# A change to a kernel

A Trainium2 kernel in Tile. Each change is traced through the code before it is run; then its result is given, and at the end why.

## The inputs

From the reference program:

~~~python
kernel_name = 'mk_adaln_d1_jaxref_r4_a8c630'
_drawn_inputs = setup_inputs
def setup_inputs(seed: int=0):
    np.random.seed(seed)
    _w = jnp.asarray
    def _L0_attn_setup():
        import jax, jax.numpy as jnp
        import numpy as np
        B, S, DIM = (2, 512, 256)
        H, DH = (16, 64)
        WIN = 128
        key = jax.random.key(seed)
        k1, k2, k3 = jax.random.split(key, 3)
        x = jax.random.normal(k1, (B, S, DIM), dtype=jnp.float32)
        Wqkv = jax.random.normal(k2, (DIM, 3 * H * DH), dtype=jnp.float32) * DIM ** (-0.5)
        Wout = jax.random.normal(k3, (H * DH, DIM), dtype=jnp.float32) * (H * DH) ** (-0.5)
        return {'x': x, 'Wqkv': Wqkv, 'Wout': Wout}
    _L0_attn_in = _L0_attn_setup()
    def _L0_ffn_setup():
        import math
        import jax, jax.numpy as jnp
        import numpy as np
        B, L, D, FF, E, K = (4, 512, 256, 1024, 8, 2)
        CAPACITY_FACTOR = 1.25
        T = B * L
        CAP = math.ceil(CAPACITY_FACTOR * T * K / E)
        key = jax.random.key(seed)
        ks = jax.random.split(key, 7)
        return {'h': jax.random.normal(ks[0], (B, L, D), dtype=jnp.float32), 'gate_w': 0.02 * jax.random.normal(ks[1], (E, D), dtype=jnp.float32), 'gate_b': jnp.zeros((E,), dtype=jnp.float32), 'W1': 0.02 * jax.random.normal(ks[2], (E, D, FF), dtype=jnp.float32), 'b1': jnp.zeros((E, FF), dtype=jnp.float32), 'W2': 0.02 * jax.random.normal(ks[3], (E, FF, D), dtype=jnp.float32), 'b2': jnp.zeros((E, D), dtype=jnp.float32)}
    _L0_ffn_in = _L0_ffn_setup()
    _L0_c = _w((lambda *s: np.random.randn(*s).astype(np.float32) * 0.05)(2, 256))
    _L0_wmod = _w((lambda *s: np.random.randn(*s).astype(np.float32) * 0.05)(256, 6 * 256) * 256 ** (-0.5))
    _d = {'L0_attn_x': _L0_attn_in['x'], 'L0_attn_Wqkv': _L0_attn_in['Wqkv'], 'L0_attn_Wout': _L0_attn_in['Wout'], 'L0_ffn_gate_w': _L0_ffn_in['gate_w'], 'L0_ffn_gate_b': _L0_ffn_in['gate_b'], 'L0_ffn_W1': _L0_ffn_in['W1'], 'L0_ffn_b1': _L0_ffn_in['b1'], 'L0_ffn_W2': _L0_ffn_in['W2'], 'L0_ffn_b2': _L0_ffn_in['b2'], 'L0_c': _L0_c, 'L0_wmod': _L0_wmod}
    _x0 = _d['L0_attn_x']
    _d['L0_attn_x'] = jax.random.normal(jax.random.fold_in(jax.random.key(seed), 1), (2, 2048, 256), dtype=_x0.dtype)
    del _x0
    return _d
def setup_inputs(seed=0):
    import zlib
    import numpy as np
    out = dict(_drawn_inputs(seed))
    spreads = {'L0_ffn_gate_b': (0.0, 0.8), 'L0_ffn_b1': (0.0, 0.8), 'L0_ffn_b2': (0.0, 0.8)}
    factors = {'L0_ffn_gate_w': 5.811, 'L0_ffn_W1': 7.522, 'L0_ffn_W2': 6.024}
    for name, (base, spread) in spreads.items():
        noise = np.random.default_rng([zlib.crc32(name.encode()), seed]).standard_normal(out[name].shape)
        drawn = base * np.exp(spread * noise) if base else spread * noise
        out[name] = jnp.asarray(drawn.astype(out[name].dtype))
    for name, factor in factors.items():
        out[name] = (out[name] * factor).astype(out[name].dtype)
    return out
~~~

## The kernel

This version passes the check below. Parts that the changes do not touch are left out, as marked.

~~~python
from contextlib import ExitStack
import concourse.bass as bass
import concourse.tile as tile
from concourse import mybir
from concourse._compat import with_exitstack
from concourse.masks import make_identity
FP = mybir.dt.float32
FR = mybir.dt.float32r
I32 = mybir.dt.int32
AF = mybir.ActivationFunctionType
ALU = mybir.AluOpType
AX = mybir.AxisListType
PSUM = bass.MemoryType.PSUM
DRAM = bass.MemoryType.DRAM
P = 128
EPS = 1e-5
MASKED = -1e30
LOG_TINY = -87.33654
BIG = 3.0e38
@with_exitstack
def adaln_block_kernel(
    ctx: ExitStack,
# ... lines 23 to 29 left out
    b1: bass.AP,
    w2: bass.AP,
    b2: bass.AP,
    c: bass.AP,
    wmod: bass.AP,
    out: bass.AP,
):
    nc = tc.nc
    B, S, D = x.shape
    DH = 64
    H = wqkv.shape[1] // 3 // DH
    HD = H * DH
    E, _, FF = w1.shape
    CAP = 640
    KC = 2
    BUF = KC * CAP
    NSLOT = E * BUF
    T = B * S
    NT = T // P
    ND = D // P
    NP = H // 2
    NF = FF // P
    NB = BUF // P
    SBT = 2
    NG = NT // SBT
    GPB = S // P // SBT
    TS = SBT * P
    EARLY = (4 * P, 4 * P)
    WIDE = 6
    QSCALE = DH ** -0.5
    ROW = D + 2 + B * E
    TOK = D
    WGT = D + 2
    xf = x.rearrange("b s d -> (b s) d")
    of = out.rearrange("b s d -> (b s) d")
    dram = ctx.enter_context(tc.tile_pool(name="dram", bufs=1, space=DRAM))
    xbuf = dram.tile([NSLOT, ROW], FP, name="xbuf", tag="xbuf")
    const = ctx.enter_context(tc.tile_pool(name="const", bufs=1))
    bigw = ctx.enter_context(tc.tile_pool(name="bigw", bufs=1))
    stage = ctx.enter_context(tc.tile_pool(name="stage", bufs=2))
    ring = {}
    def bank(name, shape=(P, 512)):
        return ring["pool"].tile(list(shape), FP, tag="ring", name=name, bufs=ring["bufs"])
    ident = const.tile([P, P], FP, name="ident")
    gbr = const.tile([P, B, D], FP, name="gbr")
    rowd = dram.tile([B, 4, D], FP, name="rowd", tag="rowd")
    b1T = const.tile([P, E * NF], FP, name="b1T")
    tri = const.tile([P, P], FP, name="tri")
    ones = const.tile([P, P], FP, name="ones")
    gwT = const.tile([P, ND, E], FP, name="gwT")
    gbias = const.tile([P, E], FP, name="gbias")
    rev = const.tile([P, E], FP, name="rev")
    pref = const.tile([P, NT + 1, KC, E], FP, name="pref")
    tokid = const.tile([P, NT], I32, name="tokid")
    shift = const.tile([P, 2], FP, name="shift")
    fill = const.tile([P, E], I32, name="fill")
    eps = const.tile([P, SBT], FP, name="eps")
    mhalf = const.tile([P, SBT], FP, name="mhalf")
    xp = ctx.enter_context(tc.tile_pool(name="xp", bufs=3))
    cl = ctx.enter_context(tc.tile_pool(name="close", bufs=2))
    small = ctx.enter_context(tc.tile_pool(name="small", bufs=3))
    rows = {}
    def load_rows(b):
        rows["at"] = cl.tile([P, 3, D], FP, tag="rows", name=f"rows_{b}", bufs=1)
        nc.sync.dma_start(
            out=rows["at"].rearrange("p i d -> p (i d)"),
            in_=rowd[b : b + 1, 0:3, :].rearrange("a i d -> a (i d)").to_broadcast([P, 3 * D]),
        )
    def load(src, shape, name, pool=stage, tag="raw"):
        raw = pool.tile(shape, FP, tag=tag, name=f"raw_{name}")
        nc.sync.dma_start(out=raw, in_=src)
        return raw
    def upper(hi, raw, scale=None):
        return nc.scalar.copy(hi, raw) if scale is None else nc.scalar.mul(hi, raw, scale)
    def lower(hi, lo, raw, scale=None, eng=nc.vector):
        if scale is None:
            return eng.tensor_tensor(lo, raw, hi, ALU.subtract)
        return eng.scalar_tensor_tensor(lo, raw, scale, hi, ALU.mult, ALU.subtract)
    def split(hi, lo, raw):
        return upper(hi, raw), lower(hi, lo, raw)
    class Expert:
        def __init__(self, e):
            self.e, self.w, self.raws, self.pieces = e, None, {}, self.steps()
        def parts(self):
            if self.w is None:
                tag = ("big", "odd")[self.e % 2]
                self.w = bigw.tile(
                    [P, 2, ND * FF + NF * D], FR, tag=tag, name=f"we_{self.e}", bufs=1
                )
            return (
                self.w[:, :, 0 : ND * FF].rearrange("p a (k f) -> p a k f", k=ND),
                self.w[:, :, ND * FF :].rearrange("p a (k d) -> p a k d", k=NF),
            )
        def get(self, i):
            e, s = self.e, slice(i % 2 * FF // 2, (i % 2 + 1) * FF // 2)
            if i < 2:
                src, shape = w1[e, :, s].rearrange("(k p) f -> p k f", p=P), [P, ND, FF // 2]
            else:
                src, shape = w2[e, s, :].rearrange("(k p) d -> p k d", p=P), [P, NF // 2, D]
            self.raws[i] = load(src, shape, f"w_{e}_{i}")
        def use(self, i, eng):
            wa, wb = self.parts()
            if i < 2:
                s = slice(i * FF // 2, (i + 1) * FF // 2)
                hi, lo = wa[:, 0, :, s], wa[:, 1, :, s]
            else:
                s = slice((i - 2) * NF // 2, (i - 1) * NF // 2)
                hi, lo = wb[:, 0, s, :], wb[:, 1, s, :]
            raw = self.raws.pop(i)
            parts = upper(hi, raw), lower(hi, lo, raw, eng=eng)
            for part in parts:
                if self.e > 1:
                    tc.keep_in_program_order(part)
        def steps(self):
            for i in range(2):
                self.get(i)
            yield
            for i in range(4):
                self.use(i, nc.gpsimd if self.e == 1 else nc.vector)
                if i < 2:
                    self.get(i + 2)
                yield
    attn = ExitStack()
    aw = attn.enter_context(tc.tile_pool(name="attn_w", bufs=1))
    wq = bigw.tile([P, 2, ND, 3 * HD], FR, tag="big", name="wq")
    wo = aw.tile([P, 2, NP, D], FR, name="wo")
    after = aw.tile([P, P], FP, name="after")
    within = aw.tile([P, P], I32, name="within")
    kr = bigw.tile([P, 2, NP, 2 * SBT, P], FR, tag="odd", name="kr")
    cols = aw.tile([P, 2, ND, B], FP, name="cols")
    def load_x(g):
        xg = xp.tile([P, SBT, D], FP, tag="x", name=f"x_{g}")
        nc.sync.dma_start(
            out=xg, in_=xf[g * TS : (g + 1) * TS, :].rearrange("(t p) d -> p t d", p=P)
        )
        return xg
    wk = attn.enter_context(tc.tile_pool(name="work", bufs=2, reuse_waits="tile"))
    wl = attn.enter_context(tc.tile_pool(name="work_late", bufs=2, reuse_waits="tile"))
    psa = attn.enter_context(tc.tile_pool(name="psa", bufs=2, space=PSUM, reuse_waits="tile"))
    ring.update(pool=psa, bufs=6)
    def norm_stats(src, name):
        mv = small.tile([P, SBT, 2], FP, tag="mv", name=f"mv_{name}")
        for t in range(SBT):
            st = small.tile([P, 6], FP, tag="st", name=f"st_{name}_{t}")
            nc.vector.bn_stats(st, src[:, t, :])
            nc.vector.bn_aggr(mv[:, t, :], st)
        ve = small.tile([P, SBT], FP, tag="ve", name=f"ve_{name}")
        nc.gpsimd.tensor_tensor(ve, mv[:, :, 1], eps, ALU.add)
        rs = small.tile([P, SBT], FP, tag="rs", name=f"rs_{name}")
        nc.gpsimd.tensor_tensor(rs, ve, mhalf, ALU.pow)
        return mv, rs
    def passes(out_, pairs, start=True, stop=True, **kw):
        last = len(pairs) - 1
        for n, ((ah, al), (bh, bl)) in enumerate(pairs):
            for i, (a, b) in enumerate(((ah, bh), (ah, bl), (al, bh))):
                nc.tensor.matmul(
                    out=out_, lhsT=a, rhs=b,
                    start=start and n == 0 and i == 0,
                    stop=stop and n == last and i == 2, **kw,
                )
    qs, vs, xs, hs = {}, {}, {}, {}
    def keep_warm(n):
        tp = bank("idle")
        for i in range(n):
            nc.tensor.transpose(tp[:, i % 4 * P : (i % 4 + 1) * P], ident, ident)
    def norm(g):
# ... lines 196 to 199 left out
        z = wk.tile([P, SBT, D], FP, tag="t2", name=f"z_{g}")
# ... lines 201 to 213 left out
        hT = wk.tile([P, ND, TS], FP, tag="t2", name=f"hT_{g}")
# ... lines 215 to 221 left out
        hh = wk.tile([P, ND, TS], FR, tag="hh", name=f"hh_{g}")
        hl = wk.tile([P, ND, TS], FR, tag="hl", name=f"hl_{g}")
        if g:
            yield
            nc.scalar.copy(hh, hT)
            yield
        else:
            for k in range(ND):
                nc.scalar.copy(hh[:, k, :], hT[:, k, :])
            yield
        nc.vector.tensor_tensor(hl, hT, hh, ALU.subtract)
        hs[g] = (hh, hl)
        yield
    def project_qk(g, p2, i):
        hh, hl = hs[g]
        slot = (g % 2) * SBT
        pq = bank(f"pq_{g}_{p2}_{i}")
        for j in range(2):
            f = slice(i * HD + (2 * p2 + j) * P, i * HD + (2 * p2 + j + 1) * P)
            passes(
                pq[:, j * TS : (j + 1) * TS],
                [
                    ((wq[:, 0, k, f], wq[:, 1, k, f]), (hh[:, k, :], hl[:, k, :]))
                    for k in range(ND)
                ],
            )
        if i == 0:
            qh = wk.tile([P, 2, TS], FR, tag="qh", name=f"qh_{g}_{p2}", bufs=3)
            ql = wk.tile([P, 2, TS], FR, tag="ql", name=f"ql_{g}_{p2}", bufs=3)
            qs[g, p2] = (qh, ql)
            src, dh, dl = pq.rearrange("p (j t) -> p j t", j=2), qh, ql
        else:
            src = pq.rearrange("p (j t n) -> p j t n", j=2, t=SBT)
            dh, dl = (kr[:, n, 2 * p2 : 2 * p2 + 2, slot : slot + SBT, :] for n in range(2))
        return dh, dl, src
    def part(dh, dl, src):
        nc.scalar.copy(dh, src)
        nc.vector.tensor_tensor(dl, src, dh, ALU.subtract)
    def project_v(g, t, hf):
        hh, hl = hs[g]
        pv = bank(f"pv_{g}_{t}_{hf}")
        f = slice(2 * HD + hf * 512, 2 * HD + (hf + 1) * 512)
        passes(
            pv,
            [
                (
                    (hh[:, k, t * P : (t + 1) * P], hl[:, k, t * P : (t + 1) * P]),
                    (wq[:, 0, k, f], wq[:, 1, k, f]),
                )
# ... lines 271 to 273 left out
        v = wl.tile([P, 512], FP, tag=f"v{t}{hf}", name=f"v_{g}_{t}_{hf}", bufs=1 + (t or hf))
# ... lines 275 to 282 left out
    first = norm(0)
    start = ExitStack()
    sp = start.enter_context(tc.tile_pool(name="setup", bufs=1))
    cr = sp.tile([B * ND, P], FP, name="cr")
# ... lines 287 to 289 left out
    def load_mod(m):
        wms[m] = sp.tile([P, ND, 2 * D], FP, tag="wm", name=f"wm_{m}")
        nc.sync.dma_start(
            out=wms[m],
            in_=wmod.rearrange("(k p) f -> p k f", p=P)[:, :, 2 * m * D : (2 * m + 2) * D],
        )
    load_mod(0)
    def columns(n):
        i, j = divmod(n, 3)
        return slice(j * HD + i * HD // 2, j * HD + (i + 1) * HD // 2)
    def weights(n):
        raw = load(
            wqkv[:, columns(n)].rearrange("(k p) f -> p k f", p=P), [P, ND, HD // 2], f"wq{n}",
            *((sp, "wm") if n == 2 else ()),
        )
        hi, lo = (wq[:, m, :, columns(n)] for m in range(2))
        scale = None if n % 3 else QSCALE
        yield
        upper(hi, raw, scale)
        yield
        lower(hi, lo, raw, scale)
    def weights_out(i):
        s = slice(i * NP // 2, (i + 1) * NP // 2)
        raw = load(
            wout[i * HD // 2 : (i + 1) * HD // 2, :].rearrange("(k p) d -> p k d", p=P),
            [P, NP // 2, D], f"wo{i}",
        )
        hi, lo = (wo[:, m, s, :] for m in range(2))
        yield
        upper(hi, raw)
        yield
        lower(hi, lo, raw, eng=nc.gpsimd)
    parts_ = [weights(n) for n in range(6)] + [weights_out(i) for i in range(2)]
    def high(n):
        next(parts_[n])
    def low(n):
        next(parts_[n], None)
        if n != 2 and n < 6:
            next(parts_[n + (3 if n < 2 else 2)])
    for n in range(2):
        next(parts_[n])
    xs[1] = load_x(1)
    gw = sp.tile([E, D], FP, name="gw")
    nc.sync.dma_start(out=gw, in_=gate_w)
    b1r = sp.tile([E * NF, P], FP, name="b1r")
# ... lines 335 to 344 left out
    zero = sp.tile([P, P], FP, name="zero")
# ... lines 346 to 350 left out
    wf = sp.tile([P, P], FP, name="wf")
# ... lines 352 to 356 left out
    irev = sp.tile([P, E], I32, name="irev")
# ... lines 358 to 363 left out
    sg = sp.tile([B * ND, P], FP, name="sg")
    nc.scalar.activation(sg, cr, AF.Exp, scale=-1.0)
    nc.vector.tensor_scalar(sg, sg, 1.0, None, ALU.add)
    nc.vector.reciprocal(sg, sg)
    nc.vector.tensor_tensor(sg, sg, cr, ALU.mult)
# ... lines 369 to 372 left out
    scT = sp.tile([P, B, ND], FP, name="scT")
    nc.vector.tensor_copy(scT.rearrange("p b k -> p (b k)"), tp[:, 0 : B * ND])
    blank = sp.tile([P, ROW], FP, name="blank")
    nc.gpsimd.memset(blank, 0.0)
    nc.gpsimd.memset(blank[:, TOK : TOK + 1].bitcast(I32), 2 * T)
    def modulation(m):
        mr = bank(f"mod_{m}")
        for k in range(ND):
            nc.tensor.matmul(
                out=mr[0:B, :], lhsT=scT[:, :, k], rhs=wms[m][:, k, :],
                start=(k == 0), stop=(k == ND - 1),
            )
        return mr
    keep_warm(6)
    mr = modulation(0)
    next(parts_[2])
    wide2 = sp.tile([B, 2, D], FP, tag="wide", name="wide_0").rearrange("b i d -> b (i d)")
# ... lines 390 to 399 left out
    nc.vector.tensor_scalar(
        colf[:, ND * B : 2 * ND * B], mc[:, ND * B : 2 * ND * B], 1.0, None, ALU.add
    )
    nc.vector.tensor_copy(colf[:, 0 : ND * B], mc[:, 0 : ND * B])
# ... lines 404 to 413 left out
    sgn = sp.tile([B, D], FP, name="sgn")
    mag = sp.tile([B, D], FP, name="mag")
    def second_half():
# ... lines 417 to 429 left out
        nc.tensor.transpose(
            tp[:, ND * E : ND * E + E * NF], b1r, ident[0 : E * NF, 0 : E * NF]
        )
        nc.vector.tensor_copy(gwT.rearrange("p k e -> p (k e)"), tp[:, 0 : ND * E])
        nc.vector.tensor_copy(b1T, tp[:, ND * E : ND * E + E * NF])
        yield
        for g in range(2):
# ... lines 437 to 439 left out
            wide = sp.tile([B, 2, D], FP, tag="wide", name=f"wide_{g + 1}")
            gate, plain = (mr[0:B, 0:D], mr[0:B, D:]) if g == 0 else (mr[0:B, D:], mr[0:B, 0:D])
            nc.vector.tensor_scalar(sgn, gate, 0.0, 2.0, ALU.is_ge, ALU.mult)
            nc.vector.tensor_scalar(sgn, sgn, -1.0, None, ALU.add)
            nc.vector.tensor_tensor(mag, gate, sgn, ALU.mult)
            nc.vector.scalar_tensor_tensor(
# ... lines 446 to 449 left out
            else:
                nc.vector.tensor_scalar(wide[:, 0, :], plain, 1.0, None, ALU.add)
            nc.sync.dma_start(out=rowd[:, 2 * g : 2 * g + 2, :], in_=wide)
            yield
# ... lines 454 to 456 left out
    def clear(i):
        nc.sync.dma_start(
            out=xbuf[i * CAP : (i + 1) * CAP, :].rearrange("(p n) d -> p n d", p=P),
            in_=blank.rearrange("p (a d) -> p a d", a=1).to_broadcast([P, CAP // P, ROW]),
        )
    def key_blocks(g, t):
        own = (g % 2) * SBT + t
        before = (own - 1) % (2 * SBT)
        if before < own:
            return slice(before, own + 1), 0
        return slice(own, before + 1, before - own), 1
    scs, pms, mxs, dens, pTs, avs = {}, {}, {}, {}, {}, {}
    def scores(g, hp):
# ... lines 470 to 472 left out
        for t in range(SBT):
            blk, bef = key_blocks(g, t)
            lo = P if first and t == 0 else 0
            if lo:
                blk = slice(blk.start, blk.start + 1) if bef else slice(blk.stop - 1, blk.stop)
# ... lines 478 to 488 left out
    def pack(g, hp):
        sc = scs.pop((g, hp))
        pm = wk.tile([P, 2, SBT, P], FP, tag="pm", name=f"pm_{g}_{hp}", bufs=4)
# ... lines 492 to 514 left out
    def maximum(g, hp):
        mx = small.tile([P, 2, SBT], FP, tag="mx", name=f"mx_{g}_{hp}")
        nc.vector.tensor_reduce(
            mx.rearrange("p h t -> p (h t)"), pms[g, hp].rearrange("p h t k -> p (h t) k"), AX.X,
            ALU.max, negate=True,
        )
        mxs[g, hp] = mx
    def exps(g, hp, tiles):
        pm, mx = pms[g, hp], mxs[g, hp]
        if (g, hp) not in dens:
            dens[g, hp] = small.tile([P, 2, SBT], FP, tag="den", name=f"den_{g}_{hp}", bufs=4)
        den = dens[g, hp]
        for i in tiles:
            h, t = divmod(i, SBT)
            nc.scalar.activation(
                pm[:, h, t, :], pm[:, h, t, :], AF.Exp, bias=mx[:, h, t : t + 1],
                accum_out=den[:, h, t : t + 1],
            )
    def normalize(g, hp):
        pm, den = pms[g, hp], dens.pop((g, hp))
        rd = small.tile([P, 2, SBT], FP, tag="rd", name=f"rd_{g}_{hp}")
        nc.vector.reciprocal(rd, den)
        pmv = pm.rearrange("p h t k -> p (h t) k")
        nc.gpsimd.tensor_tensor(
            pmv, pmv,
            rd.rearrange("p h (t a) -> p (h t) a", a=1).to_broadcast([P, 2 * SBT, P]),
            ALU.mult,
        )
    tps = {}
    def turn(g, hp):
        pm = pms.pop((g, hp))
        tp = bank(f"tp_{g}_{hp}", (P, 2, SBT, P))
        for h in range(2):
            for t in range(SBT):
                nc.tensor.transpose(tp[:, h, t, :], pm[:, h, t, :], ident)
        tps[g, hp] = tp
    def unpack(g, hp):
        t0 = 1 if g % GPB == 0 else 0
        n = SBT - t0
        pT = wl.tile([P, 2, SBT, 2, P], FP, tag="pT", name=f"pT_{g}_{hp}")
# ... lines 555 to 565 left out
    def values(g, hp):
# ... lines 567 to 574 left out
        for n, (v, lo, hi, q0) in enumerate(parts):
            for h in range(2):
                nc.tensor.matmul(
                    out=av[h * DH : (h + 1) * DH, q0 : q0 + hi - lo],
                    lhsT=v[:, f0 + h * DH : f0 + (h + 1) * DH],
                    rhs=pT[:, h, lo:hi],
                    start=(n == 0), stop=(n == len(parts) - 1), skip_group_check=True,
                )
        ah = wl.tile([P, TS], FR, tag="ah", name=f"ah_{nm}")
        al = wl.tile([P, TS], FR, tag="al", name=f"al_{nm}")
# ... lines 585 to 588 left out
    def out_project(g, hp):
        ah, al = avs.pop((g, hp))
        if hp == 0:
            pos[g] = psa.tile([P, SBT, D], FP, tag="po", name=f"po_{g}")
        for t in range(SBT):
            s = slice(t * P, (t + 1) * P)
            passes(
                pos[g][:, t, :],
                [((ah[:, s], al[:, s]), (wo[:, 0, hp, :], wo[:, 1, hp, :]))],
                start=(hp == 0 and t == 0), stop=(hp == NP - 1), skip_group_check=True,
            )
    def close(g):
# ... lines 601 to 605 left out
        def wide2(a):
            return a.rearrange("p (t d) -> p t d", t=1).to_broadcast([P, SBT, D])
        h2 = cl.tile([P, SBT, ROW], FP, tag="h2", name=f"h2_{g}")
        hd = h2[:, :, 0:D]
        nc.vector.tensor_tensor(hd, po, wide2(rows["at"][:, 0, :]), ALU.mult)
        nc.vector.tensor_tensor(xg, xg, hd, ALU.add)
        nc.sync.dma_start(
# ... lines 613 to 617 left out
        for t in range(SBT):
# ... lines 619 to 621 left out
            )
        adder.tensor_tensor(hd, hd, wide2(rows["at"][:, 2, :]), ALU.mult)
        adder.tensor_tensor(hd, hd, wide2(rows["at"][:, 1, :]), ALU.add)
        nc.gpsimd.memset(h2[:, :, D:ROW], 0.0)
        nc.gpsimd.tensor_copy(
            h2[:, :, TOK : TOK + 1].bitcast(I32),
            tokid[:, j0 : j0 + SBT].rearrange("p (t a) -> p t a", a=1),
        )
        if g % GPB == GPB - 1 and b + 1 < B:
            load_rows(b + 1)
        yield
# ... lines 633 to 637 left out
        h2T = cl.tile([P, SBT * ND, P], FP, tag="h2T", name=f"h2T_{g}", bufs=1)
# ... lines 639 to 647 left out
        lg = small.tile([P, SBT, E], FP, tag="lg", name=f"lg_{g}")
# ... lines 649 to 652 left out
        def tile3(name):
            return small.tile([P, SBT, E], FP, tag=name, name=f"{name}_{g}", bufs=2)
        def tile2(name, n=SBT):
            return small.tile([P, n], FP, tag=name, name=f"{name}_{g}", bufs=2)
        def wide(a):
            return a.rearrange("p (t a) -> p t a", a=1).to_broadcast([P, SBT, E])
        revb = rev.rearrange("p (a e) -> p a e", a=1).to_broadcast([P, SBT, E])
        top = tile2("top")
        nc.vector.tensor_reduce(top, lg, AX.X, ALU.max)
        d = tile3("d")
        nc.vector.tensor_tensor(d, lg, wide(top), ALU.subtract)
        nc.vector.tensor_scalar(d, d, LOG_TINY, None, ALU.max)
        yield
        ex = tile3("ex")
        nc.scalar.activation(ex, d, AF.Exp)
        oh = small.tile([P, SBT, KC, E], FP, tag="oh", name=f"oh_{g}")
        pick = small.tile([P, SBT, KC], FP, tag="pick", name=f"pick_{g}")
        for k in range(KC):
# ... lines 671 to 679 left out
            if k + 1 < KC:
                gone = tile3("gone")
                nc.vector.tensor_scalar(gone, oh[:, :, k, :], MASKED, None, ALU.mult)
                nc.vector.tensor_tensor(d, d, gone, ALU.add)
                yield
# ... lines 685 to 692 left out
        def totals(j, name):
# ... lines 694 to 698 left out
            both = small.tile([P, KC, E], FP, tag="both", name=f"both_{name}", bufs=2)
            nc.vector.tensor_scalar(
                both.rearrange("p k e -> p (k e)"), tot[:, 0 : KC * E], float(CAP), None, ALU.min
            )
            total = small.tile([P, E], FP, tag="total", name=f"total_{name}", bufs=2)
            nc.vector.tensor_tensor(total, both[:, 0, :], both[:, 1, :], ALU.add)
            return total
        nc.tensor.matmul(out=cnt[:, 0:n], lhsT=tri, rhs=ohf, start=True, stop=False)
        nc.tensor.matmul(
# ... lines 708 to 711 left out
        counts = small.tile([P, n], FP, tag="counts", name=f"counts_{g}", bufs=2)
        nc.vector.tensor_copy(counts, cnt[:, 0:n])
        if g in (NG - 3, NG - 1):
# ... lines 715 to 718 left out
            )
            nc.vector.tensor_scalar(shift[:, e : e + 1], shift[:, e : e + 1], 0.0, None, ALU.max)
        yield
        sm = tile2("sm")
# ... lines 723 to 731 left out
        def own(counts, name):
            mine = small.tile([P, SBT, KC, E], FP, tag="mine", name=f"{name}_mine_{g}", bufs=2)
            nc.vector.tensor_tensor(mine, counts, oh, ALU.mult)
            r = tile2(name, SBT * KC)
            nc.vector.tensor_reduce(r, mine.rearrange("p t k e -> p (t k) e"), AX.X, ALU.add)
            return r
        kept = small.tile([P, SBT, KC, E], FP, tag="kept", name=f"kept_{g}", bufs=2)
        nc.vector.tensor_scalar(
            kept.rearrange("p t k e -> p (t k e)"), counts, float(CAP), None, ALU.min
        )
        both = tile3("all")
        nc.vector.tensor_tensor(both, kept[:, :, 0, :], kept[:, :, 1, :], ALU.add)
        pos_ = own(
            both.rearrange("p t (a e) -> p t a e", a=1).to_broadcast([P, SBT, KC, E]), "pos"
        )
        rank = own(counts.rearrange("p (t k e) -> p t k e", t=SBT, k=KC), "rank")
        yield
        over = tile2("over", SBT * KC)
        nc.vector.tensor_scalar(over, rank, float(CAP), float(2 * NSLOT), ALU.is_ge, ALU.mult)
        rows_of = NSLOT
        if late:
            rows_of = NSLOT - EARLY[0]
            for e in range(1 if g < NG - 1 else 2):
                sel = tile2("sel", SBT * KC)
                nc.vector.tensor_scalar(
                    sel, pk, float((E - e) * P), shift[:, e : e + 1], ALU.is_equal, ALU.mult
                )
                nc.vector.tensor_tensor(pos_, pos_, sel, ALU.add)
        slot = tile2("slot", SBT * KC)
        nc.vector.scalar_tensor_tensor(slot, pk, float(NB), pos_, ALU.mult, ALU.subtract)
        sslot = small.tile([P, SBT * KC], I32, tag="sslot", name=f"sslot_{g}")
        nc.vector.scalar_tensor_tensor(sslot, over, -1.0, slot, ALU.add, ALU.add)
        for t in range(SBT):
            yield
            for k in range(KC):
                put = nc.gpsimd.indirect_dma_start(
                    out=xbuf[0:rows_of, :],
                    out_offset=bass.IndirectOffsetOnAxis(
                        ap=sslot[:, t * KC + k : t * KC + k + 1], axis=0
                    ),
                    in_=h2[:, t, :],
                    in_offset=None,
                    bounds_check=rows_of - 1,
                    oob_is_err=False,
                ).ins
                for other in placed:
                    tc.declare_no_dep(put, other, reason="different rows")
                placed.append(put)
        if g == NG - 1:
            total = totals(NT, "all")
            nc.vector.tensor_tensor(total[:, 0:2], total[:, 0:2], shift, ALU.add)
            nc.vector.tensor_copy(fill, total)
    LAG = 2
    items = []
    for e in range(E):
        head = 2 if e < 2 else 4 if e == E - 1 else WIDE
        ends = [0, *range(4, NB + 1, 2)] if e == 1 else [0, *range(head, NB + 1, 2)]
        items += [(e, range(lo, hi)) for lo, hi in zip(ends, ends[1:])]
    NI = len(items)
    xts, xTs, hms, yps, b2s = {}, {}, {}, {}, {}
    def narrow(q):
        return q > NI - NB // 2 + 1
    def load_b2(e):
        pool = mp if e else const
        b2s[e] = pool.tile([P, D], FP, tag="b2", name=f"b2_{e}")
        nc.sync.dma_start(out=b2s[e], in_=b2[e : e + 1, :].to_broadcast([P, D]))
    def load_slots(q, more=0):
        e, tiles = items[q]
        hi = items[q + more][1].stop
        m = hi - tiles.start
        if q < 2:
            xt = (cl if q else early).tile([P, m, ROW], FP, tag="xt", name=f"xt_{q}", bufs=1)
        else:
            w = WIDE if m > 4 or not more else 4
            xt = mp.tile([P, w, ROW], FP, tag=f"xt{w}", name=f"xt_{q}", bufs=1 if w == 4 else 3)
        r0 = (E - e) * BUF - hi * P
        nc.sync.dma_start(
            out=xt[:, 0:m, :], in_=xbuf[r0 : r0 + m * P, :].rearrange("(n p) d -> p n d", p=P)
        )
        for i in range(q, q + more + 1):
            t = items[i][1]
            xts[i] = xt[:, hi - t.stop : hi - t.start, :]
    def turn_slots(q, n0):
        tiles = items[q][1]
        if n0 == 0:
            w = len(tiles)
            if q and (w > 2 or q == 6 or items[q - 1][0] == E - 1 and items[q - 1][1].start == 0):
                w = WIDE
            xTs[q] = [
                xp.tile([P, ND, w * P], FR, tag="x", name=f"xT{i}_{q}") if q == 1 else
                (mp if q else early).tile([P, ND, w * P], FR, tag=f"xT{i}{w}", name=f"xT{i}_{q}")
                for i in range(2)
            ]
        m = min(2, len(tiles) - n0)
        if m <= 0:
            return
        tp = bank(f"tp_x{q}_{n0}")
        tpv = tp.rearrange("p (d s) -> p d s", d=ND)
        for n in range(m):
            for d in range(ND):
                turned = nc.tensor.transpose(
                    tpv[:, d, n * P : (n + 1) * P], xts[q][:, n0 + n, d * P : (d + 1) * P], ident
                )
                if q > 6:
                    tc.keep_in_program_order(turned)
        s = slice(n0 * P, (n0 + m) * P)
        split(xTs[q][0][:, :, s], xTs[q][1][:, :, s], tpv[:, :, 0 : m * P])
    def first_layer(q, f):
        e, tiles = items[q]
        wa = experts[e].parts()[0]
        xh, xl = xTs[q]
        bias = b1T[:, e * NF + f : e * NF + f + 1]
        W = len(tiles) * P
        pool, w, bufs = (mp, WIDE * P, 1) if q else (early, W, 1)
        per = w // W
        if f % per == 0:
            first_layer.at = [
                pool.tile([P, w], FR, tag=f"hm{i}", name=f"hm{i}_{q}_{f}", bufs=2 + bufs)
                for i in range(2)
            ]
        o = (f % per) * W
        hh, hl = (a[:, o : o + W] for a in first_layer.at)
        nw = (W + 511) // 512
        for i in range(nw):
            s = slice(i * W // nw, (i + 1) * W // nw)
            ph = bank(f"ph_{q}_{f}_{i}")
            phv = ph[:, 0 : W // nw]
            passes(
                phv,
                [
                    (
                        (wa[:, 0, d, f * P : (f + 1) * P], wa[:, 1, d, f * P : (f + 1) * P]),
                        (xh[:, d, s], xl[:, d, s]),
                    )
                    for d in range(ND)
                ],
            )
            if q < 2:
                nc.scalar.activation(phv, phv, AF.Relu, bias=bias)
                nc.scalar.copy(hh[:, s], phv)
            else:
                nc.scalar.activation(hh[:, s], phv, AF.Relu, bias=bias)
                nc.vector.tensor_scalar(phv, phv, bias, 0.0, ALU.add, ALU.max)
            nc.vector.tensor_tensor(hl[:, s], phv, hh[:, s], ALU.subtract)
        hms[q, f] = (hh, hl)
    def second_layer(q, f, only=None):
        e, tiles = items[q]
        wb = experts[e].parts()[1]
        hh, hl = hms[q, f]
        two = 1 if narrow(q) else 2
        if q not in yps:
            if q:
                yps[q] = [
                    pm_.tile([P, 2, D], FP, tag=f"y{i}", name=f"y{i}_{q}")
                    for i in range((len(tiles) + two - 1) // two)
                ]
            else:
                yps[q] = [psa.tile([P, 2, D], FP, tag="po", name="y0")]
        for n in range(len(tiles)):
            if only is not None and n != only:
                continue
            s = slice(n * P, (n + 1) * P)
            passes(
                yps[q][n // two][:, n % two, :],
                [((hh[:, s], hl[:, s]), (wb[:, 0, f, :], wb[:, 1, f, :]))],
                start=(f == 0 and n % two == 0), stop=(f == NF - 1), skip_group_check=True,
            )
    scales = {}
    def scale_of(q, n):
        o = WGT + items[q][0]
        pool = mp if q else early
        gw_ = pool.tile([P, D], FP, tag="gw", name=f"gw_{q}_{n}", bufs=6 if q else 2)
        wt = [xts[q][:, n, o + b * E : o + b * E + 1] for b in range(B)]
        scaled = nc.scalar.mul(gw_, gbr[:, 0, :], wt[0])
        if q not in (0, 1, 5):
            tc.keep_in_program_order(scaled)
        nc.vector.scalar_tensor_tensor(gw_, gbr[:, 1, :], wt[1], gw_, ALU.mult, ALU.add)
        tok = pool.tile([P, 1], I32, tag="tok", name=f"tok_{q}_{n}", bufs=7 if q else 2)
        nc.gpsimd.tensor_copy(tok, xts[q][:, n, TOK : TOK + 1].bitcast(I32))
        return gw_, tok
    given = {}
    ready = []
    def results(q, n0, m):
        e = items[q][0]
        two = 1 if narrow(q) else 2
        if q:
            ys = mp.tile([P, 2, D], FP, tag="ys", name=f"ys_{q}_{n0}", bufs=4)
        else:
            ys = early.tile([P, 2, D], FP, tag="ys", name=f"ys_{q}_{n0}")
        nc.vector.tensor_tensor(
            ys[:, 0:m, :], yps[q][n0 // two][:, 0:m, :],
            b2s[e].rearrange("p (a d) -> p a d", a=1).to_broadcast([P, m, D]), ALU.add,
        )
        ready.extend((q, n0 + i, ys[:, i, :]) for i in range(m))
    def give():
        for q, n, y in ready:
            gw_, tok = scales.pop((q, n))
            (nc.vector if items[q][0] == E - 1 else nc.gpsimd).tensor_tensor(y, y, gw_, ALU.mult)
            add = nc.gpsimd.indirect_dma_start(
                out=of,
                out_offset=bass.IndirectOffsetOnAxis(
                    ap=tok[:, 0:1], axis=0
                ),
                in_=y,
                in_offset=None,
                bounds_check=T - 1,
                oob_is_err=False,
                compute_op=ALU.add,
            )
            ins = add.ins
            for other in given.get(q, ()):
                tc.declare_no_dep(ins, other, reason="different rows")
            given.setdefault(q, []).append(ins)
        ready.clear()
    NU = NG * NP
    NW = NU // 2
    VALUES = [[(0, 0)], [(1, 0)], [(0, 1)], [(1, 1)]]
    LAST_VALUES = [[(0, 0), (1, 0)], [(0, 1)], [], []]
    NORM = ["0B", "1A", "1H", "1H", "2A", "2B"]
    CLOSE = ["0H", "1A", "1B", "2H", "3H", "4A", "4B", "5H", "6A", "6B", "6C", "6C", "6C"]
    LATE = {
# ... lines 953 to 956 left out
    SECOND = "0B 0M 0M 0C 1B 1S 1V 2H 3H 3V 4A 4A 5A 5A".split()
    places, closes = {}, {}
    def place(work, w, at):
        for a in at:
            places.setdefault((w + int(a[0]), a[1]), []).append(work)
    for g in range(NG):
        if g:
            place(norm(g), (g - 1) * (NP // 2), NORM)
        closes[g] = close(g)
        place(closes[g], g * (NP // 2) + 6, LATE.get(g, CLOSE))
    def layers(q):
        for f in range(NF + LAG):
            if f < NF:
                first_layer(q, f)
            if f >= LAG:
                second_layer(q, f - LAG)
            n = f - 8 + 2 * q if q < 2 else f
            if 0 <= n < len(items[q][1]):
                scales[q, n] = scale_of(q, n)
            yield
        for n0 in range(0, len(items[q][1]), 2):
            results(q, n0, 2)
    experts = {e: Expert(e) for e in range(2)}
    place(experts[0].pieces, NW - 4, ["0A"])
    def go(w, at):
        for work in places.pop((w, at), ()):
            next(work, None)
    def pair(w):
        return [divmod(u, NP) for u in (2 * w, 2 * w + 1)] if 0 <= w < NW else [None, None]
    def iteration(w):
        g, p2 = divmod(w, NP // 2)
        if p2 == NP // 2 - 1 and g and g + 2 < NG:
            xs[g + 2] = load_x(g + 2)
        for i in range(2 * w - 2, 2 * w):
# ... lines 991 to 1051 left out
    for w in range(NW - 2):
        if w == E * KC // 2 + 1:
            start.close()
            early = attn.enter_context(tc.tile_pool(name="early", bufs=1, reuse_waits="tile"))
        iteration(w)
    before, early_on, A, C, Z = pair(NW - 5), pair(NW - 4), pair(NW - 3), pair(NW - 2), pair(NW - 1)
    G = NG - 1
    first = layers(0)
    def use(e):
        next(experts[e].pieces, None)
    def out(g):
        next(closes[g], None)
    load_b2(0)
    load_slots(0)
# ... lines 1066 to 1143 left out
    out(NG - 2)
    out(NG - 2)
    next(first)
    for u in Z:
        out_project(*u)
    out(NG - 2)
    out(NG - 2)
    out(G)
    next(first)
    out(G)
    out(NG - 2)
    next(first)
    turn_slots(1, 0)
    use(1)
    out(G)
    next(first)
    next(first)
    use(1)
    next(first, None)
    give()
    attn.close()
    mp = ctx.enter_context(tc.tile_pool(name="moe", bufs=2, reuse_waits="tile"))
    pm_ = ctx.enter_context(tc.tile_pool(name="pmoe", bufs=1, space=PSUM, reuse_waits="tile"))
    ring.update(pool=pm_, bufs=5)
    def start_expert(e):
        if e < E and e not in experts:
            experts[e] = Expert(e)
            load_b2(e)
    def piece(e):
        start_expert(e)
        if e < E:
            next(experts[e].pieces, None)
    load_slots(5)
    load_b2(1)
    second = layers(1)
    for f in range(NF + LAG + 1):
        next(second, None)
        if f in (0, 1, 2, 4, 6, 7, 8):
            out(G)
        if f == 4:
            use(1)
        if f in (5, 7):
            turn_slots(5, f - 5)
    third = layers(5)
    for f in range(NF + LAG + 1):
        next(third, None)
        if f < 2:
            out(G)
        if f == 1:
            out(G)
            load_slots(2, 2)
            load_slots(6, 2)
        if f == 0:
            give()
            piece(2)
        if f == 7:
            turn_slots(2, 0)
    order.__exit__(None, None, None)
    def item(q, steps):
        m = len(items[q][1])
        for f in range(NF + (0 if narrow(q) else LAG)):
            if f < NF:
                first_layer(q, f)
            for step in steps.get(f, ()):
                step()
            if f >= LAG and not narrow(q):
                second_layer(q, f - LAG)
            n = f - 1 if q > 1 else f - 5
            if 0 <= n < m:
                scales[q, n] = scale_of(q, n)
        if narrow(q):
            for n in range(m):
                for f in range(NF):
                    second_layer(q, f, n)
                results(q, n, 1)
                give()
        else:
            for n0 in range(0, m, 2):
                results(q, n0, min(2, m - n0))
            give()
    def do(f, *a):
        return lambda: f(*a)
    def fills():
        _, v = nc.values_load_multi_w_load_instructions(
            fill[0:1, 0:E], min_val=0, max_val=BUF
        )
        filled.extend(v)
    def further(q):
        e, tiles = items[q]
        with tc.If(filled[e] > tiles.start * P):
            more = q + 1 < NI and items[q + 1][0] == e
            item(q, {3: [do(turn_slots, q + 1, 0)]} if more else {})
            if more:
                further(q + 1)
    filled = []
    PIECES = (0, 2, 3, 4, 6)
    item(
        2,
        {
            0: [give],
            1: [do(load_slots, 9)],
            2: [fills],
            3: [do(turn_slots, 6, 0)],
            7: [do(turn_slots, 3, 0)],
        },
    )
    further(3)
    more = {f: [do(piece, 2)] for f in (0, 1, 4, 5)}
    more[7] = [do(turn_slots, 7, 0)]
    for i in range(3):
        more.setdefault(2 + 2 * i, []).append(do(turn_slots, 9, 2 * i))
    item(6, more)
    further(7)
    heads = [q for q in range(9, NI) if items[q][1].start == 0]
    for q, q2 in zip(heads, heads[1:] + [NI]):
        e = items[q][0]
        more = {f: [do(piece, e + 1)] for f in PIECES}
        more[0].insert(0, do(load_slots, q + 1, q2 - q - 2))
        more.setdefault(7, []).append(do(turn_slots, q + 1, 0))
        if q2 < NI:
            more.setdefault(1, []).append(do(load_slots, q2))
            for i in range(3):
                more.setdefault(4 + i, []).append(do(turn_slots, q2, 2 * i))
        item(q, more)
        further(q + 1)
_INS = [
    "L0_attn_x", "L0_attn_Wqkv", "L0_attn_Wout", "L0_ffn_gate_w", "L0_ffn_gate_b", "L0_ffn_W1",
    "L0_ffn_b1", "L0_ffn_W2", "L0_ffn_b2", "L0_c", "L0_wmod",
]
def kernel(**inputs):
    import numpy as _np
    import concourse.bacc as _bacc
    from concourse.bass_utils import run_bass_kernel_spmd as _run
    nc = _bacc.Bacc("TRN2", target_bir_lowering=False, num_devices=1)
    arrays, args = {}, []
    for name in _INS:
        a = _np.ascontiguousarray(inputs[name])
        arrays[f"in_{name}_dram"] = a
        args.append(
            nc.dram_tensor(f"in_{name}_dram", a.shape, mybir.dt.from_np(a.dtype), kind="ExternalInput").ap()
        )
    shape = arrays["in_L0_attn_x_dram"].shape
    args.append(nc.dram_tensor("out_0_dram", shape, FP, kind="ExternalOutput").ap())
    with tile.TileContext(nc, schedule_with_timeline_sim=True) as tc:
        adaln_block_kernel(tc, *args)
    r = _run(nc, [arrays], core_ids=[0])
    return r.results[0]["out_0_dram"]
~~~

## The check

Each version is built for the chip and then run in the instruction-level simulator with its race detector on. The run must end, and the outputs must be finite and agree with the reference within bounds. A version can fail by a data race, a semaphore race, a deadlock, NaN or inf, wrong values, a read of memory that it has not written, or a refusal by the build. The simulator fills memory that was never written with NaN and refuses most reads of bytes that still belong to an earlier tile. Tile gives a tile its slot at its first write; tiles of one tag take their slots in the order in which the code first writes them, while other ready work may be reordered; a deadlock over slots is found when the kernel is built.

## Change 1, to the kernel above

~~~diff
--- before.py
+++ after.py
@@ -85,8 +85,9 @@
     fill = const.tile([P, E], I32, name="fill")
     eps = const.tile([P, SBT], FP, name="eps")
     mhalf = const.tile([P, SBT], FP, name="mhalf")
-    xp = ctx.enter_context(tc.tile_pool(name="xp", bufs=3))
-    cl = ctx.enter_context(tc.tile_pool(name="close", bufs=2))
+    passing = ExitStack()
+    xp = passing.enter_context(tc.tile_pool(name="xp", bufs=3, side="right"))
+    cl = passing.enter_context(tc.tile_pool(name="close", bufs=2, side="right"))
     small = ctx.enter_context(tc.tile_pool(name="small", bufs=3))
     rows = {}
     def load_rows(b):
@@ -803,7 +804,8 @@
             xt = (cl if q else early).tile([P, m, ROW], FP, tag="xt", name=f"xt_{q}", bufs=1)
         else:
             w = WIDE if m > 4 or not more else 4
-            xt = mp.tile([P, w, ROW], FP, tag=f"xt{w}", name=f"xt_{q}", bufs=1 if w == 4 else 3)
+            pool = mp if q < 9 else later
+            xt = pool.tile([P, w, ROW], FP, tag=f"xt{w}", name=f"xt_{q}", bufs=1 if w == 4 else 2)
         r0 = (E - e) * BUF - hi * P
         nc.sync.dma_start(
             out=xt[:, 0:m, :], in_=xbuf[r0 : r0 + m * P, :].rearrange("(n p) d -> p n d", p=P)
@@ -836,17 +838,20 @@
                     tc.keep_in_program_order(turned)
         s = slice(n0 * P, (n0 + m) * P)
         split(xTs[q][0][:, :, s], xTs[q][1][:, :, s], tpv[:, :, 0 : m * P])
+    BY_SCALAR = (0, 1, 2, 6)
     def first_layer(q, f):
         e, tiles = items[q]
         wa = experts[e].parts()[0]
         xh, xl = xTs[q]
         bias = b1T[:, e * NF + f : e * NF + f + 1]
         W = len(tiles) * P
-        pool, w, bufs = (mp, WIDE * P, 1) if q else (early, W, 1)
+        pool, w, tag = (mp, WIDE * P, "hm") if q else (early, W, "hm")
+        if q and len(tiles) == 2 and not narrow(q):
+            w, tag = W, "hn"
         per = w // W
         if f % per == 0:
             first_layer.at = [
-                pool.tile([P, w], FR, tag=f"hm{i}", name=f"hm{i}_{q}_{f}", bufs=2 + bufs)
+                pool.tile([P, w], FR, tag=f"{tag}{i}", name=f"hm{i}_{q}_{f}", bufs=3)
                 for i in range(2)
             ]
         o = (f % per) * W
@@ -866,7 +871,7 @@
                     for d in range(ND)
                 ],
             )
-            if q < 2:
+            if q in BY_SCALAR:
                 nc.scalar.activation(phv, phv, AF.Relu, bias=bias)
                 nc.scalar.copy(hh[:, s], phv)
             else:
@@ -1199,10 +1204,12 @@
         if f == 7:
             turn_slots(2, 0)
     order.__exit__(None, None, None)
-    def item(q, steps):
+    passing.close()
+    later = ctx.enter_context(tc.tile_pool(name="later", bufs=2, side="right", reuse_waits="tile"))
+    def item(q, steps, then=None):
         m = len(items[q][1])
         for f in range(NF + (0 if narrow(q) else LAG)):
-            if f < NF:
+            if f < NF and (q, f) not in hms:
                 first_layer(q, f)
             for step in steps.get(f, ()):
                 step()
@@ -1221,6 +1228,9 @@
             for n0 in range(0, m, 2):
                 results(q, n0, min(2, m - n0))
             give()
+        if then is not None:
+            for f in range(LAG):
+                first_layer(then, f)
     def do(f, *a):
         return lambda: f(*a)
     def fills():
@@ -1246,13 +1256,14 @@
             3: [do(turn_slots, 6, 0)],
             7: [do(turn_slots, 3, 0)],
         },
+        then=6,
     )
     further(3)
     more = {f: [do(piece, 2)] for f in (0, 1, 4, 5)}
     more[7] = [do(turn_slots, 7, 0)]
     for i in range(3):
         more.setdefault(2 + 2 * i, []).append(do(turn_slots, 9, 2 * i))
-    item(6, more)
+    item(6, more, then=9)
     further(7)
     heads = [q for q in range(9, NI) if items[q][1].start == 0]
     for q, q2 in zip(heads, heads[1:] + [NI]):
@@ -1264,7 +1275,7 @@
             more.setdefault(1, []).append(do(load_slots, q2))
             for i in range(3):
                 more.setdefault(4 + i, []).append(do(turn_slots, q2, 2 * i))
-        item(q, more)
+        item(q, more, then=q2 if q2 < NI else None)
         further(q + 1)
 _INS = [
     "L0_attn_x", "L0_attn_Wqkv", "L0_attn_Wout", "L0_ffn_gate_w", "L0_ffn_gate_b", "L0_ffn_W1",
~~~

### Trace

1. The hunks, in order.
 - `xp` and `cl` move from `ctx` to a separate stack `passing`, with `side="right"`; sizes and tags are unchanged.
 - `load_slots`: tag `xt6` goes from 3 buffers to 2. Items from 9 on take `xt6` and `xt4` from a pool `later`.
 - `first_layer`: two-tile items that are not narrow, in `mp`, take new tags `hn0`/`hn1` of width 256 with 3 buffers; the others keep `hm`.
 - `q < 2` becomes `q in BY_SCALAR`, adding 2 and 6.
 - `passing.close()` and the opening of `later` follow `order.__exit__`.
 - `item` gains `then`, which runs two first-layer steps of another item early, and skips steps already in `hms`.
 - Calls: item 2 gets `then=6`, item 6 gets `then=9`, and each head gets the next head.

2. Item numbering, with E=8, NB=10. Expert 0: items 0-4, two tiles each. Expert 1: item 5 (tiles 0-3), then 6, 7, 8. Experts 2 to 6: heads 9, 12, 15, 18, 21 of six tiles, each with two items of two tiles. Expert 7: head 24 of four tiles, then 25, 26, 27. NI=28, and `narrow` holds for q > 24. Thus `hn` serves 1, 2, 3, 4, 6, 7, 8, 10, 11 and so on to 23. `hm` in `mp` serves 5, the heads and 25-27.

3. Space. ROW = 256+2+16 = 274, so 1096 bytes a row. `later`: two `xt6` of 6576 plus one `xt4` of 4384 = 17536 bytes per partition. `passing` held `x` 3×2048 = 6144, `rows` 3072, `h2` 2×2×1096 = 4384, `h2T` 2048, `xt_1` 2192: 17840 at least. `later` therefore fits in the vacated right side. On the left, `mp` loses one `xt6` and the `xt4` (10960) and gains `hn`, 2×3×1024 = 6144: 4816 less. Before the close, the left and right pools add up to what one side held. No overflow follows.

4. Does anything use `passing` after the close? `xp` serves `load_x` and `xT{i}_1`; `cl` serves `rows`, the `close` tiles and `xt_1`. Item 1 runs through `layers(1)`, exhausted in the `second` loop (`NF + LAG + 1` calls); its `scale_of` reads are in there too. The last `out(G)` is at f=1 of the `third` loop. Later `turn_slots` calls have q ≠ 1 and take `mp`. The scatters that read `h2` are tracked accesses, so tiles of `later` on those bytes wait for them. `later` is bound before the first q ≥ 9 load, which is `1: [do(load_slots, 9)]` of item 2. This closes.

5. `xt6` in `mp` with 2 buffers: the first writes are items 5, 2, 6 (`load_slots(5)`, `load_slots(2, 2)`, `load_slots(6, 2)`). The third must wait for `xt_5`. Its last reader is `scale_of(5, 3)` at f=3 of `third`, which the code places after the load at f=1. Is that a cycle? `scale_of(5, 3)` needs `gw` slots: 2 for item 1 plus 4 for item 5, with 6 buffers, and `tok` has 7. It needs nothing from `xt_6`. The load waits on the sync queue; the weight gets of `piece(2)` at f=0 precede it. First use of `xt_6` is `turn_slots(6, 0)` in item 2. No cycle is visible. The region is still under `order`, whose entry is in a left-out part; if that demanded one global order over engines, this load could not be placed. That remains an uncertainty, not a finding.

6. `xt6` in `later`: 9, 12, 15, 18, 21, 24, 25. While item 9 runs, 12 is loaded; 15 is loaded in item 12, after `scale_of(9, 5)`. The last, `load_slots(25, 2)`, has m=6 and runs in item 24, when 21 is done. `xt4`: `load_slots(10, 1)` has m=4; `load_slots(13, 1)` follows `further(10)` in the code. Both close.

7. Are the operands of `then` ready? For 6: `turn_slots(6, 0)` at step 3 of item 2, weights of expert 1 already complete. For 9: `turn_slots(9, 0/2/4)` at steps 2, 4, 6 of item 6; expert 2's pieces are one at `third` f=0 and four at steps 0, 1, 4, 5, so its get and four uses are all done. For 12: PIECES gives five pieces in item 9, turns at 4, 5, 6. For 24: n0=4 gives m=0 and returns; tiles 0-3 are turned. The weight tile used early has a different tag from the one `further` still reads (`big` against `odd`), so neither is overwritten.

8. `first_layer.at`: per = 768//768 = 1 for six tiles, 768//512 = 1 for four, 256//256 = 1 for `hn`. Only 25-27 have per = 3, and those are never prefetched, so no stale `at` is picked up. `hms[6, 0]` and `hms[6, 1]` hold the slices; `item(6)` skips exactly f=0 and 1 and its `second_layer` reads them.

9. The `hn` slots around `further(3)`. After item 2, 6_0 and 6_1 hold two of three slots until `second_layer(6, 0)` and `(6, 1)`, which come after the conditional. Item 3 in the conditional then has one slot. 3_0 takes it; 3_1 needs a release. Deadlock? 3_0 is released by `second_layer(3, 0)`, coded at f=2 behind the matmuls of f=1 and f=2. Those matmuls write ring banks, not `hn`. In plain engine order PE does ph_3_1, ph_3_2, then `second_layer(3, 0)`; the first two occupy two of 5 banks. The latter needs only 3_0 and `yps[3]`, free after item 2's `results`. Then 3_1 gets the slot.

10. At f=3: ph_3_3, tp_x4_0, then `second_layer(3, 1)`; waiting banks are 3_2, 3_3 and the transpose, still under 5. `scale_of(3, 0)`, pinned, stands behind the activation of 3_1 on ScalarE, and that one needs only step 9's release. Item 4 repeats this. Slots come from a free pool, so 3_1 need not wait for 6_0. The conditional is slow but moves.

11. `hm` around the others: 9_0, 9_1 held over `further(7)`, which uses `hn` alone; the same for 12 to 24. Item 9 at f=2 takes the third; f=3 follows `second_layer(9, 0)`. Items 25-27 need three `hm` tiles at once (f=0, 3, 6), and item 24 has released all three by then.

12. BY_SCALAR for 2 and 6: ScalarE reads and writes fp32 PSUM, allowed by the Trainium skill's PSUM page, then copies to `hh`, and VectorE subtracts. The ReLU is stored in `phv` before the copy, so high plus low is the same value. The two engines depend through `phv` and `hh`, which Tile orders.

13. Weighing. No fault is certain. The riskiest new access is the write of hm_3_1 with two `hn` slots held across the conditional; the line that closes it is `second_layer(q, f - LAG)` inside item 3 itself, which frees 3_0 without 6's data. Next is `xt_6` waiting on `xt_5` under `order`. The forecast is a pass, with deadlock over slots as the residual danger.

Verdict before the run: it passes the check (chance of passing: 75 in 100).

### Result

The version deadlocked.

~~~text
DeadlockException: Deadlock detected!
Tile b2_3_14100 (needed by I-14101, InstDMACopy from kernel.py::798) is waiting for a slot of tag 'b2' of pool 'moe' (bufs=2); all of that tag's slots are held by b2_1_12345, b2_2_12638.
Tile raw_w_2_2_13530 (needed by I-13531, InstDMACopy from kernel.py::101) is waiting for a slot of tag 'raw' of pool 'stage' (bufs=2); all of that tag's slots are held by raw_w_2_0_12640, raw_w_2_1_12642.
Tile xt_13_14877 (needed by I-14878, InstDMACopy from kernel.py::810) is waiting for a slot of tag 'xt4' of pool 'later' (bufs=1); all of that tag's slots are held by xt_10_14098.
Tile xt_15_14885 (needed by I-14886, InstDMACopy from kernel.py::810) is waiting for a slot of tag 'xt6' of pool 'later' (bufs=2); all of that tag's slots are held by xt_12_14106, xt_9_12924.
Tile we_2_13527 (needed by I-13528, InstTensorCopy from kernel.py::104) is waiting for a slot of tag 'big' of pool 'bigw' (bufs=1); all of that tag's slots are held by we_0_11727.
Tile hm0_3_0_13187 (needed by I-13186, BassTileConditionalBlock from kernel.py::1243) is waiting for a slot of tag 'hn0' of pool 'moe' (bufs=3); only 2 of that tag's slots are held (by hm0_6_0_13162, hm0_6_1_13174), but this control-flow block can't start until as many are free as its body uses.
If the tiles on a line above must be live at the same time, raise bufs= for their tag or give some of them another tag.
  line 1298, in kernel: with tile.TileContext(nc, schedule_with_timeline_sim=True) as tc:
~~~

## Trying a fix

The last message line carries the fault: the conditional block that first writes hm0_3_0, `further(3)`, cannot start although only 2 of the 3 `hn0` slots are held, by hm0_6_0 and hm0_6_1. Item 3 writes eight `hn0` tiles, so its body uses all 3 slots, and a block needs them free before it begins. `then=6` writes 6_0 and 6_1 in front of the block; `second_layer(6, 0)` and `(6, 1)` come behind it. The cycle is closed, and b2_3, raw_w_2_2, we_2, xt_13 and xt_15 queue behind it. Step 9 counted slots inside the block as if it could start with one. A repair must keep item 6 out of any tag the block uses. No item in `further(3)` uses `hm`, and later prefetches, for 9 to 24, already lie there.

~~~diff
--- before.py
+++ after.py
@@ -848,5 +848,5 @@
         pool, w, tag = (mp, WIDE * P, "hm") if q else (early, W, "hm")
         if q and len(tiles) == 2 and not narrow(q):
-            w, tag = W, "hn"
+            w, tag = W, "hm" if q == 6 else "hn"
         per = w // W
         if f % per == 0:
~~~

Item 2 releases its `hn` tiles before `further(3)`, so all three are free. Item 6 keeps width 256 in the larger `hm` slots: `per` stays 1, no stale `first_layer.at` arises, and no space is added. Its first two tiles plus one make three slots, as for item 9, whose prefetch follows the last use of item 6. Only items 25 to 27 use `hm` in a block, with nothing prefetched then. A hidden fault in pool space or another tag remains the risk. Chance of passing: 82 in 100.

The patched version passed the check.

The run confirms that the block starts once item 6 keeps no `hn` slot; the patched version was not run on a chip. This cures the fault: `then=6` still runs ahead of `further(3)`, with no ordering added. Item 6 gives up the narrow tag, filling only 256 of the 768 columns of each `hm` slot. Dropping `then=6` would also free the slots, but would lose that early work. So "must keep item 6 out of any tag the block uses" was too strict: item 6 may use `hn`, as long as it holds no slot of it across the block that the block needs.

## Why change 1 failed

The rule comes from the message: a control-flow block starts only when, for each tag whose tiles are all first written inside it, as many slots are free as its whole body uses. A release inside the body cannot help it to start, and a release that can only come after it comes too late.

The kernel before the change had no `then`, so no first-layer tile was held over a conditional.

On a chip. The build stops while the instructions are being ordered, so no program exists and nothing reaches a chip.

The trace in hindsight. Step 9 stood at the right place and closed it wrongly: "Item 3 in the conditional then has one slot. 3_0 takes it; 3_1 needs a release." Step 10 builds on this with "3_1 need not wait for 6_0". Both treat a block under `tc.If` as straight code.

Step 11 was right for 9, whose held tiles are `hm` while `further(7)` uses `hn`. That contrast marked item 6 as the exception, and the patched version puts it on the same footing as item 9. Step 5's worry about `xt_6` does not appear in the message. Step 13 ranked the right tag and block first, but then cited a release inside the blocked body.

To carry over. When a change starts an item's work ahead of a Tile conditional, count for each tag the slots still held across the block and the slots that its whole body uses. If the two together exceed `bufs`, the held slots are of tiles that the block does not use, and their releases can only come after the block, the build deadlocks.
